# A change to a kernel

A Trainium2 kernel in raw Bass. Each change is traced through the code before it is run; then its result is given, and at the end why.

## The inputs

The reference program's inputs, by name, type and shape:

~~~text
x: float32 [2, 2048, 640]
ctx_2048: float32 [2, 77, 1024]
fside_Bx4x4_0: float32 [2, 4, 4]
L0_xattn_w_q: float32 [640, 640]
L0_xattn_w_k: float32 [1024, 640]
L0_xattn_w_v: float32 [1024, 640]
L0_xattn_w_k_ip: float32 [1024, 640]
L0_xattn_w_v_ip: float32 [1024, 640]
L0_xattn_w_out: float32 [640, 640]
L0_xattn_b_out: float32 [640]
~~~

## The kernel

This version passes the check below.

~~~python
from contextlib import ExitStack
import concourse.bass as bass
from concourse import mybir
F32 = mybir.dt.float32
F32R = mybir.dt.float32r
ALU = mybir.AluOpType
ACT = mybir.ActivationFunctionType
AX_X = mybir.AxisListType.X
P = 128
BATCH, SEQ, D, C = 2, 2048, 640, 1024
HEADS, DH = 20, 32
DUMMY, IP = 4, 4
TOKENS = 77
TEXT = TOKENS - DUMMY - IP
IMG = DUMMY + IP
IMG_PAD = 32
CTX_COLS = 2 * TEXT + IMG_PAD
BOXES = 4
GRID_W, GRID_H = 64, 32
NEG = -10000.0
SCALE = float(DH) ** -0.5
KD = D // P
KC = C // P
SQ = 32
KEYS = 96
KB = KEYS // SQ
QB = P // SQ
HG = P // DH
GW = HG * TOKENS
W = 512
QT = W // P
TILES = SEQ // W
UNITS = BATCH * TILES * KD
AHEAD_Q, AHEAD_S = 2, 1
LATE = KD - 2
K_SLOTS, V_SLOTS, AHEAD_K = 2, 3, 2
V_SLOT, V_ROUND = (0, 1, 2, 0, 2), (0, 0, 0, 1, 1)
V_OLD = {3: 0, 4: 2}
X_JOBS = {0: (0, 1, 2), 1: (3, 4)}
WO_JOBS = {4: (0, 1), 6: (2,), 7: (3,), 8: (4,)}
BEHIND_OUT = KD + 1
def xattn_kernel(nc, x, ctx, bbox, grid, eye, w_q, w_k, w_v, w_k_ip, w_v_ip, w_out, b_out, out):
    es = ExitStack()
    at = {}
    top = [-(-nc.sbuf_base // 32) * 32]
    def sb(name, shape, dt=F32):
        at[name] = top[0]
        n = 4
        for s in shape[1:]:
            n *= s
        top[0] += -(-n // 32) * 32
        assert top[0] <= nc.sbuf_usable_end, (name, top[0], nc.sbuf_usable_end)
        return nc.alloc_sbuf_tensor_at(name, shape, dt, offset=at[name])
    def over(name, owner, shape, offset=0):
        return nc.alloc_sbuf_tensor_at(name, shape, F32, offset=at[owner] + offset)
    def sem(name):
        return es.enter_context(nc.semaphore(name))
    with es:
        stage = sb("stage", [P, KD, D])
        x_hi = sb("x_hi", [P, BATCH, KD, W], F32R)
        x_lo = sb("x_lo", [P, BATCH, KD, W], F32R)
        wq_hi = sb("wq_hi", [P, KD, D], F32R)
        wq_lo = sb("wq_lo", [P, KD, D], F32R)
        wo_hi = sb("wo_hi", [P, KD, D], F32R)
        wo_lo = sb("wo_lo", [P, KD, D], F32R)
        k = sb("k", [P, BATCH, KD, TOKENS])
        v = sb("v", [P, BATCH * KB, D])
        q = sb("q", [P, 2, W])
        prob = sb("prob", [P, 2, QT * HG, KEYS])
        prob_t = sb("prob_t", [P, 2, QT * HG, KEYS])
        o_hi = sb("o_hi", [P, BATCH, KD, W], F32R)
        o_lo = sb("o_lo", [P, BATCH, KD, W], F32R)
        eye_sb = sb("eye_sb", [P, P + BATCH * (KEYS - TEXT)])
        ident = eye_sb[:, 0:P]
        fold = eye_sb[:, P:P + BATCH * (KEYS - TEXT)].rearrange("p (b n) -> p b n", b=BATCH)
        vt = sb("vt", [P, BATCH * KB, QB, SQ])
        mask = sb("mask", [P, BATCH, TILES, QT, IMG])
        bias = sb("bias", [P, KD])
        box = sb("box", [P, BATCH, BOXES, 4])
        grid_sb = sb("grid_sb", [P, 1 + TILES * QT])
        text_max = sb("text_max", [P, 2, QT, HG])
        img_max = sb("img_max", [P, 2, QT, HG])
        den = sb("den", [P, 2, 2, QT * HG])
        rden = sb("rden", [P, 2, 2, QT * HG])
        scratch = sb("scratch", [P, BATCH * TILES * QT * (2 * BOXES + 1) + 2 * BATCH * BOXES])
        img_part = sb("img_part", [P, 2, P])
        res = sb("res", [P, 2, W])
        half = KD * W * 4
        x0_raw = over("x0_raw", "o_lo", [P, KD, W])
        wk_raw = over("wk_raw", "o_hi", [P, K_SLOTS, KC, P], half)
        wki_raw = over("wki_raw", "o_lo", [P, K_SLOTS, KC, P], half)
        wv_raw = over("wv_raw", "wo_hi", [P, V_SLOTS, KC, P])
        wvi_raw = over("wvi_raw", "wo_lo", [P, V_SLOTS, KC, P])
        ctx_sb = over("ctx_sb", "res", [P, KC, CTX_COLS])
        assert at["res"] + KC * CTX_COLS * 4 <= nc.sbuf_usable_end
        ps = es.enter_context(nc.psum_tensor("ps", [P, 8, 512], F32))
        Q_BANK, OUT_BANK, SPARE_BANK = 4, 5, 6
        LAST_BANKS = [Q_BANK, SPARE_BANK, OUT_BANK, 0, 1]
        O_COL = 320
        o_blocks = ps[:, 0:QB, O_COL:O_COL + QT * SQ].rearrange("p a (n r) -> p n a r", r=SQ)
        V_BANK, PART_COL = 6, 256
        K_BANKS = [5, 7, 5, 5, 5]
        k_places = [ps[:, bank, 0:BATCH * TOKENS].rearrange("p (b n) -> p b n", b=BATCH) for bank in K_BANKS]
        v_place = ps[:, V_BANK, 0:BATCH * KEYS].rearrange("p (b n) -> p b n", b=BATCH)
        v_turned = ps[:, V_BANK:V_BANK + 2, :].rearrange("p b (k n) -> p (b k) n", n=P)[:, 2:2 + BATCH * KB, :]
        stage_loaded = [sem(f"stage_loaded{k}") for k in range(KD)]
        stage_hi = sem("stage_hi")
        stage_lo = sem("stage_lo")
        x0_loaded = [sem(f"x0_loaded{k}") for k in range(KD)]
        x0_hi = sem("x0_hi")
        x0_lo = sem("x0_lo")
        grid_loaded = sem("grid_loaded")
        eye_loaded = sem("eye_loaded")
        bias_loaded = sem("bias_loaded")
        ctx_loaded = sem("ctx_loaded")
        wk_loaded = [sem(f"wk_loaded{s}") for s in range(K_SLOTS)]
        wki_loaded = [sem(f"wki_loaded{s}") for s in range(K_SLOTS)]
        wv_loaded = [sem(f"wv_loaded{s}") for s in range(V_SLOTS)]
        wvi_loaded = [sem(f"wvi_loaded{s}") for s in range(V_SLOTS)]
        k_part_made = sem("k_part_made")
        k_part_copied = sem("k_part_copied")
        v_part_made = sem("v_part_made")
        v_part_copied = sem("v_part_copied")
        mask_step = sem("mask_step")
        kt_made = sem("kt_made")
        k_copied = sem("k_copied")
        vt_made = sem("vt_made")
        vt_copied = sem("vt_copied")
        v_made = sem("v_made")
        v_copied = sem("v_copied")
        q_made = sem("q_made")
        q_copied = sem("q_copied")
        scores_made = sem("scores_made")
        scores_used = sem("scores_used")
        text_max_done = sem("text_max_done")
        img_max_done = sem("img_max_done")
        shifted = sem("shifted")
        exp_done = sem("exp_done")
        sums_done = sem("sums_done")
        rden_done = sem("rden_done")
        prob_done = sem("prob_done")
        turned = sem("turned")
        o_made = sem("o_made")
        o_hi_done = sem("o_hi_done")
        o_lo_done = sem("o_lo_done")
        out_made = sem("out_made")
        res_loaded = [sem(f"res_loaded{k}") for k in range(2)]
        late_loaded = [sem(f"late_loaded{k}") for k in range(LATE)]
        finished = sem("finished")
        stored = [sem(f"stored{k}") for k in range(2)]
        def place(c):
            return (c // KD) % BATCH, c // (BATCH * KD), c % KD
        def turns(prologue, step, epilogue):
            prologue()
            for c in range(UNITS):
                step(c)
            epilogue()
        def exists(c):
            return 0 <= c < UNITS
        def is_early(c):
            return c < KD
        def is_late(c):
            return c >= UNITS - LATE
        def out_tile(c):
            if is_late(c):
                k = c - (UNITS - LATE)
                return stage[:, k, 0:W], late_loaded[k], 16
            return res[:, c % 2, :], res_loaded[c % 2], 16 * (c // 2 + 1)
        def step_jobs(c):
            if c in WO_JOBS:
                jobs = [("w_out", g) for g in WO_JOBS[c]]
            else:
                jobs = []
            first = c - c % KD + KD
            return [("x", first + k) for k in X_JOBS.get(c % KD, ()) if exists(first + k)] + jobs
        JOBS = [("w_q", g) for g in range(KD)] + [j for c in range(UNITS) for j in step_jobs(c)]
        NUMBER = {job: n for n, job in enumerate(JOBS)}
        block = es.enter_context(nc.Block())
        @block.sync
        def _(sp):
            def load(job):
                what, n = job
                src, width = {"w_q": (w_q, D), "w_out": (w_out, D), "x": (x, W)}[what]
                number = NUMBER[job]
                if number >= KD:
                    sp.wait_ge(stage_lo, number - KD + 1)
                sp.dma_start(stage[:, number % KD, 0:width], src[n]).then_inc(stage_loaded[number % KD], 16)
            def load_k(g, dst, src, loaded):
                if g >= K_SLOTS:
                    sp.wait_ge(kt_made, g - K_SLOTS + 1)
                sp.dma_start(dst[:, g % K_SLOTS, :, :], src[g]).then_inc(loaded[g % K_SLOTS], 16)
            def load_v(g, dst, src, loaded):
                if g in V_OLD:
                    sp.wait_ge(vt_made, V_OLD[g] + 1)
                sp.dma_start(dst[:, V_SLOT[g], :, :], src[g]).then_inc(loaded[V_SLOT[g]], 16)
            def residual(c):
                tile, loaded, _ = out_tile(c)
                if c < 2:
                    sp.wait_ge(vt_made, KD)
                elif is_late(c):
                    sp.wait_ge(stage_lo, len(JOBS))
                else:
                    sp.wait_ge(stored[c % 2], 16 * (c // 2))
                sp.dma_start(tile, x[c]).then_inc(loaded, 16)
            def store(c):
                sp.wait_ge(finished, c + 1)
                sp.dma_start(out[c], out_tile(c)[0]).then_inc(stored[c % 2], 16)
            def prologue():
                load(("w_q", 0))
                for kt in range(KD):
                    sp.dma_start(x0_raw[:, kt, :], x[kt]).then_inc(x0_loaded[kt], 16)
                sp.dma_start(ctx_sb[:, :, :], ctx).then_inc(ctx_loaded, 16)
                load_k(0, wk_raw, w_k, wk_loaded)
                sp.dma_start(grid_sb[:, :], grid).then_inc(grid_loaded, 16)
                sp.dma_start(box[:, :, :, :], bbox).then_inc(grid_loaded, 16)
                sp.dma_start(eye_sb[:, :], eye).then_inc(eye_loaded, 16)
                load_k(0, wki_raw, w_k_ip, wki_loaded)
                load(("w_q", 1))
                load_k(1, wk_raw, w_k, wk_loaded)
                load_k(1, wki_raw, w_k_ip, wki_loaded)
                load(("w_q", 2))
                load_k(2, wk_raw, w_k, wk_loaded)
                load_k(2, wki_raw, w_k_ip, wki_loaded)
                load(("w_q", 3))
                load_v(0, wv_raw, w_v, wv_loaded)
                load_v(0, wvi_raw, w_v_ip, wvi_loaded)
                load(("w_q", 4))
                load_k(3, wk_raw, w_k, wk_loaded)
                load_k(3, wki_raw, w_k_ip, wki_loaded)
                for job in step_jobs(0):
                    load(job)
                load_v(1, wv_raw, w_v, wv_loaded)
                load_v(1, wvi_raw, w_v_ip, wvi_loaded)
                load_k(4, wk_raw, w_k, wk_loaded)
                load_k(4, wki_raw, w_k_ip, wki_loaded)
                for job in step_jobs(1):
                    load(job)
                sp.dma_start(bias[:, :], b_out).then_inc(bias_loaded, 16)
                for g in range(2, KD):
                    load_v(g, wv_raw, w_v, wv_loaded)
                    load_v(g, wvi_raw, w_v_ip, wvi_loaded)
            def step(c):
                if c >= 2:
                    for job in step_jobs(c):
                        load(job)
                if exists(c - BEHIND_OUT + 1):
                    residual(c - BEHIND_OUT + 1)
                if exists(c - BEHIND_OUT):
                    store(c - BEHIND_OUT)
            def epilogue():
                residual(UNITS - BEHIND_OUT + 1)
                store(UNITS - BEHIND_OUT)
                for c in range(UNITS - BEHIND_OUT + 2, UNITS):
                    residual(c)
                for c in range(UNITS - BEHIND_OUT + 1, UNITS):
                    store(c)
                for k in range(2):
                    sp.wait_ge(stored[k], 16 * (UNITS // 2))
            turns(prologue, step, epilogue)
        @block.gpsimd
        def _(pool):
            def low(job):
                what, n = job
                slot = stage[:, NUMBER[job] % KD, :]
                pool.wait_ge(stage_hi, NUMBER[job] + 1)
                if what == "x":
                    b, _, kt = place(n)
                    nc.gpsimd.tensor_tensor(x_lo[:, b, kt, :], slot[:, 0:W], x_hi[:, b, kt, :].bitcast(F32),
                                            ALU.subtract).then_inc(stage_lo, 1)
                else:
                    hi, lo = {"w_q": (wq_hi, wq_lo), "w_out": (wo_hi, wo_lo)}[what]
                    nc.gpsimd.tensor_tensor(lo[:, n, :], slot, hi[:, n, :].bitcast(F32), ALU.subtract).then_inc(stage_lo, 1)
            def prologue():
                pool.wait_ge(stage_lo, 1)
                for g in range(1, 3):
                    low(("w_q", g))
            def step(c):
                par = c % 2
                pool.wait_ge(rden_done, c + 1)
                e = prob[:, par, :, :]
                nc.gpsimd.tensor_tensor(e[:, :, 0:TEXT], e[:, :, 0:TEXT],
                                        rden[:, par, 0, :].unsqueeze(2).to_broadcast([P, QT * HG, TEXT]), ALU.mult)
                nc.gpsimd.tensor_tensor(e[:, :, TEXT:TOKENS], e[:, :, TEXT:TOKENS],
                                        rden[:, par, 1, :].unsqueeze(2).to_broadcast([P, QT * HG, IMG]),
                                        ALU.mult).then_inc(prob_done, 1)
                if c < 2:
                    low(("w_q", 3 + c))
                if exists(c - 1):
                    for job in step_jobs(c - 1):
                        low(job)
            turns(prologue, step, lambda: None)
        @block.scalar
        def _(act):
            def high(job):
                what, n = job
                number = NUMBER[job]
                slot = stage[:, number % KD, :]
                act.wait_ge(stage_loaded[number % KD], 16 * (number // KD + 1))
                if what == "x":
                    b, _, kt = place(n)
                    if n >= 2 * KD:
                        act.wait_ge(q_made, (n // KD - 1) * KD)
                    nc.scalar.activation(x_hi[:, b, kt, :], slot[:, 0:W], ACT.Copy).then_inc(stage_hi, 1)
                else:
                    hi = {"w_q": wq_hi, "w_out": wo_hi}[what]
                    nc.scalar.activation(hi[:, n, :], slot, ACT.Copy).then_inc(stage_hi, 1)
            def copy_q(c):
                act.wait_ge(q_made, c + 1)
                if c >= 2:
                    act.wait_ge(scores_made, c - 1)
                nc.scalar.activation(q[:, c % 2, :], ps[:, Q_BANK, :], ACT.Copy, scale=SCALE).then_inc(q_copied, 1)
            def exp(c):
                act.wait_ge(shifted, c + 1)
                nc.scalar.activation(prob[:, c % 2, :, 0:TOKENS], prob[:, c % 2, :, 0:TOKENS], ACT.Exp).then_inc(exp_done, 1)
            def copy_k_part(g):
                act.wait_ge(k_part_made, g + 1)
                nc.scalar.activation(img_part[:, 0, :], ps[:, K_BANKS[g], PART_COL:PART_COL + P], ACT.Copy).then_inc(k_part_copied, 1)
            def copy_v_part(g):
                act.wait_ge(v_part_made, g + 1)
                nc.scalar.activation(img_part[:, 1, :], ps[:, V_BANK, PART_COL:PART_COL + P], ACT.Copy).then_inc(v_part_copied, 1)
            def copy_k(g):
                act.wait_ge(kt_made, g + 1)
                nc.scalar.activation(k[:, :, g, :], k_places[g], ACT.Copy).then_inc(k_copied, 1)
            def copy_vt(g):
                act.wait_ge(vt_made, g + 1)
                if g > 0:
                    act.wait_ge(v_made, g)
                nc.scalar.activation(vt[:, :, :, :], v_place.rearrange("p b (k r) -> p (b k) r", r=SQ)
                                     .unsqueeze(2).to_broadcast([P, BATCH * KB, QB, SQ]), ACT.Copy).then_inc(vt_copied, 1)
            def copy_v(g):
                act.wait_ge(v_made, g + 1)
                nc.scalar.activation(v[:, :, P * g:P * g + P], v_turned, ACT.Copy).then_inc(v_copied, 1)
            def o_high(c):
                b, t, g = place(c)
                act.wait_ge(o_made, c + 1)
                if c >= 2 * KD:
                    act.wait_ge(out_made, (c // KD - 1) * KD)
                nc.scalar.activation(o_hi[:, b, g, :].rearrange("p (n a r) -> p n a r", a=QB, r=SQ), o_blocks,
                                     ACT.Copy).then_inc(o_hi_done, 1)
            def prologue():
                high(("w_q", 0))
                for kt in range(KD):
                    act.wait_ge(x0_loaded[kt], 16)
                    nc.scalar.activation(x_hi[:, 0, kt, :], x0_raw[:, kt, :], ACT.Copy).then_inc(x0_hi, 1)
                copy_q(0)
                copy_k_part(0)
                copy_k(0)
                high(("w_q", 1))
                high(("w_q", 2))
                copy_q(1)
                copy_k_part(1)
                exp(0)
                copy_k(1)
                copy_k_part(2)
                high(("w_q", 3))
            def step(c):
                if c <= KD:
                    if c + AHEAD_K < KD:
                        copy_k(c + AHEAD_K)
                    if c > 0:
                        copy_v_part(c - 1)
                        copy_vt(c - 1)
                    exp(c + AHEAD_S)
                    if c > 0:
                        copy_v(c - 1)
                    copy_q(c + AHEAD_Q)
                    if c > 0:
                        o_high(c - 1)
                    if c + AHEAD_K + 1 < KD:
                        copy_k_part(c + AHEAD_K + 1)
                elif exists(c + AHEAD_Q):
                    copy_q(c + AHEAD_Q)
                    o_high(c - 1)
                    exp(c + AHEAD_S)
                else:
                    if exists(c + AHEAD_S):
                        exp(c + AHEAD_S)
                    o_high(c - 1)
                if c == 0:
                    high(("w_q", 4))
                for job in step_jobs(c):
                    high(job)
            turns(prologue, step, lambda: o_high(UNITS - 1))
        @block.vector
        def _(dve):
            def shift_text(c):
                b, t, g = place(c)
                par = c % 2
                s = ps[:, 0:HG, 0:GW].rearrange("p h (q k) -> p q h k", k=TOKENS)
                e = prob[:, par, :, :].rearrange("p (q h) k -> p q h k", h=HG)
                dve.wait_ge(scores_made, c + 1)
                nc.vector.tensor_reduce(text_max[:, par, :, :], s[:, :, :, 0:TEXT], AX_X, ALU.max).then_inc(text_max_done, 1)
                if c >= 2:
                    dve.wait_ge(turned, c - 1)
                nc.vector.tensor_tensor(e[:, :, :, TEXT:TOKENS], s[:, :, :, TEXT:TOKENS],
                                        mask[:, b, t, :, :].unsqueeze(2).to_broadcast([P, QT, HG, IMG]), ALU.add)
                dve.wait_ge(text_max_done, c + 1)
                nc.vector.tensor_tensor(e[:, :, :, 0:TEXT], s[:, :, :, 0:TEXT],
                                        text_max[:, par, :, :].unsqueeze(3).to_broadcast([P, QT, HG, TEXT]),
                                        ALU.subtract).then_inc(scores_used, 1)
            def shift_img(c):
                par = c % 2
                e = prob[:, par, :, TEXT:TOKENS]
                m = img_max[:, par, :, :].rearrange("p q h -> p (q h)")
                dve.wait_ge(scores_used, c + 1)
                nc.vector.tensor_reduce(m, e, AX_X, ALU.max).then_inc(img_max_done, 1)
                dve.wait_ge(img_max_done, c + 1)
                nc.vector.tensor_tensor(e, e, m.unsqueeze(2).to_broadcast([P, QT * HG, IMG]),
                                        ALU.subtract).then_inc(shifted, 1)
            def sums(c):
                par = c % 2
                e = prob[:, par, :, :]
                dve.wait_ge(exp_done, c + 1)
                nc.vector.tensor_reduce(den[:, par, 0, :], e[:, :, 0:TEXT], AX_X, ALU.add)
                nc.vector.tensor_reduce(den[:, par, 1, :], e[:, :, TEXT:TOKENS], AX_X, ALU.add).then_inc(sums_done, 1)
                dve.wait_ge(sums_done, c + 1)
                if c >= 2:
                    dve.wait_ge(prob_done, c - 1)
                nc.vector.reciprocal(rden[:, par, :, :], den[:, par, :, :]).then_inc(rden_done, 1)
            def turn(c):
                dve.wait_ge(prob_done, c + 1)
                if c >= 2:
                    dve.wait_ge(o_made, c - 1)
                nc.vector.transpose(prob_t[:, c % 2, :, :].rearrange("p n k -> p (n k)"),
                                    prob[:, c % 2, :, :].rearrange("p n k -> p (n k)")).then_inc(turned, 1)
            def o_low(c):
                b, t, g = place(c)
                dve.wait_ge(o_hi_done, c + 1)
                nc.vector.tensor_tensor(o_lo[:, b, g, :].rearrange("p (n a r) -> p n a r", a=QB, r=SQ), o_blocks,
                                        o_hi[:, b, g, :].bitcast(F32).rearrange("p (n a r) -> p n a r", a=QB, r=SQ),
                                        ALU.subtract).then_inc(o_lo_done, 1)
            def finish(c, bank=OUT_BANK):
                tile, loaded, n = out_tile(c)
                dve.wait_ge(out_made, c + 1)
                dve.wait_ge(loaded, n)
                if c == 0:
                    dve.wait_ge(bias_loaded, 16)
                nc.vector.scalar_tensor_tensor(out=tile, in0=ps[:, bank, :],
                                               scalar=bias[:, c % KD:c % KD + 1], in1=tile,
                                               op0=ALU.add, op1=ALU.add).then_inc(finished, 1)
            def masks():
                steps = [0]
                def then(ins):
                    steps[0] += 1
                    ins.then_inc(mask_step, 1)
                    dve.wait_ge(mask_step, steps[0])
                blocks = [P, BATCH, TILES * QT, BOXES]
                gx = grid_sb[:, 0:1]
                gy = grid_sb[:, 1:].unsqueeze(1).unsqueeze(3).to_broadcast(blocks)
                cells = BATCH * TILES * QT
                inside = scratch[:, 0:cells * BOXES].rearrange("p (b t m) -> p b t m", b=BATCH, m=BOXES)
                test = scratch[:, cells * BOXES:2 * cells * BOXES].rearrange("p (b t m) -> p b t m", b=BATCH, m=BOXES)
                any_in = scratch[:, 2 * cells * BOXES:2 * cells * BOXES + cells].rearrange("p (b t) -> p b t", b=BATCH)
                in_x = scratch[:, 2 * cells * BOXES + cells:].rearrange("p (s b m) -> p s b m", s=2, b=BATCH)
                edge = [box[:, :, :, k] for k in range(4)]
                m = mask[:, :, :, :, :].rearrange("p b t q k -> p b (t q) k")
                dve.wait_ge(grid_loaded, 32)
                nc.vector.tensor_scalar(in_x[:, 0], edge[0], gx, None, ALU.is_le)
                nc.vector.tensor_scalar(in_x[:, 1], edge[2], gx, None, ALU.is_ge)
                nc.vector.tensor_tensor(inside, gy, edge[1].unsqueeze(2).to_broadcast(blocks), ALU.is_ge)
                then(nc.vector.tensor_tensor(test, gy, edge[3].unsqueeze(2).to_broadcast(blocks), ALU.is_le))
                nc.vector.tensor_tensor(in_x[:, 0], in_x[:, 0], in_x[:, 1], ALU.mult)
                then(nc.vector.tensor_tensor(inside, inside, test, ALU.mult))
                then(nc.vector.tensor_tensor(inside, inside, in_x[:, 0].unsqueeze(2).to_broadcast(blocks), ALU.mult))
                nc.vector.tensor_scalar(m[:, :, :, DUMMY:IMG], inside, -NEG, NEG, ALU.mult, ALU.add)
                then(nc.vector.tensor_reduce(any_in, inside, AX_X, ALU.max))
                then(nc.vector.tensor_scalar(m[:, :, :, 0:DUMMY], any_in.unsqueeze(3).to_broadcast([P, BATCH, TILES * QT, DUMMY]),
                                             NEG, None, ALU.mult))
            def prologue():
                nc.vector.memset(prob[:, :, :, TOKENS:KEYS], 0.0)
                dve.wait_ge(stage_hi, 1)
                nc.vector.tensor_tensor(wq_lo[:, 0, :], stage[:, 0, :], wq_hi[:, 0, :].bitcast(F32),
                                        ALU.subtract).then_inc(stage_lo, 1)
                for kt in range(KD):
                    dve.wait_ge(x0_hi, kt + 1)
                    nc.vector.tensor_tensor(x_lo[:, 0, kt, :], x0_raw[:, kt, :], x_hi[:, 0, kt, :].bitcast(F32),
                                            ALU.subtract).then_inc(x0_lo, 1)
                masks()
                shift_text(0)
                shift_img(0)
                sums(0)
            def step(c):
                late = c >= UNITS - AHEAD_Q
                if exists(c + AHEAD_S):
                    shift_text(c + AHEAD_S)
                    shift_img(c + AHEAD_S)
                if late:
                    finish(c - BEHIND_OUT)
                if c == UNITS - 1:
                    o_low(c - 1)
                turn(c)
                if (late or c <= KD) and exists(c + AHEAD_S):
                    sums(c + AHEAD_S)
                if exists(c - 1) and c < UNITS - 1:
                    o_low(c - 1)
                if exists(c + AHEAD_S) and not late and c > KD:
                    sums(c + AHEAD_S)
                if exists(c - BEHIND_OUT) and not late:
                    finish(c - BEHIND_OUT)
            def epilogue():
                finish(UNITS - BEHIND_OUT)
                o_low(UNITS - 1)
                for c in range(UNITS - KD, UNITS):
                    finish(c, LAST_BANKS[c % KD])
            turns(prologue, step, epilogue)
        @block.tensor
        def _(pe):
            whole = range(3 * KD)
            def product(bank, w_hi, w_lo, m_hi, m_lo, b, g, n):
                kt = n // 3
                w, m = ((w_hi, m_hi), (w_hi, m_lo), (w_lo, m_hi))[n % 3]
                return nc.tensor.matmul(ps[:, bank, :], w[:, g, P * kt:P * kt + P], m[:, b, kt, :],
                                        start=(n == 0), stop=(n == 3 * KD - 1))
            def make_q(c, part):
                b, t, g = place(c)
                for n in part:
                    if n == 0:
                        if c >= 1:
                            pe.wait_ge(q_copied, c)
                        if c < KD:
                            pe.wait_ge(stage_lo, NUMBER[("w_q", c)] + 1)
                        elif g == 0:
                            pe.wait_ge(stage_lo, NUMBER[("x", c + KD - 1)] + 1)
                    if c == 0 and n % 3 == 0:
                        pe.wait_ge(x0_lo, n // 3 + 1)
                    last = product(Q_BANK, wq_hi, wq_lo, x_hi, x_lo, b, g, n)
                    if n == 3 * KD - 1:
                        last.then_inc(q_made, 1)
            def make_scores(c):
                b, t, g = place(c)
                pe.wait_ge(q_copied, c + 1)
                if c < KD:
                    pe.wait_ge(k_copied, c + 1)
                if c >= 3:
                    pe.wait_ge(o_lo_done, c - 2)
                if c >= 1:
                    pe.wait_ge(scores_used, c)
                for n in range(QT):
                    for j in range(HG):
                        rows = slice(DH * j, DH * j + DH)
                        for half in range(2):
                            at = P // 2 * half
                            last = nc.tensor.matmul(ps[at:at + P // 2, j, TOKENS * n:TOKENS * n + TOKENS],
                                                    q[rows, c % 2, P * n + at:P * n + at + P // 2],
                                                    k[rows, b, g, :], start=True, stop=True)
                last.then_inc(scores_made, 1)
            def make_o(c):
                b, t, g = place(c)
                pe.wait_ge(turned, c + 1)
                if c < KD:
                    pe.wait_ge(v_copied, c + 1)
                if exists(c + 2):
                    pe.wait_ge(scores_used, c + 3)
                if c >= 1:
                    pe.wait_ge(o_lo_done, c)
                for kb in range(KB):
                    for a in range(QB):
                        rows = slice(SQ * a, SQ * a + SQ)
                        p_t = prob_t[rows, c % 2, :, SQ * kb:SQ * kb + SQ].rearrange("p (n h) r -> p n h r", h=HG)
                        for j in range(HG):
                            last = nc.tensor.matmul(ps[DH * j:DH * j + DH, a, O_COL:O_COL + QT * SQ],
                                                    v[rows, KB * b + kb, P * g + DH * j:P * g + DH * j + DH], p_t[:, :, j, :],
                                                    start=(kb == 0), stop=(kb == KB - 1))
                last.then_inc(o_made, 1)
            def make_out(c):
                b, t, g = place(c)
                if g == 0:
                    pe.wait_ge(o_lo_done, c + KD)
                if c < KD:
                    pe.wait_ge(stage_lo, NUMBER[("w_out", g)] + 1)
                if c >= 1:
                    pe.wait_ge(finished, c)
                for n in whole:
                    last = product(OUT_BANK, wo_hi, wo_lo, o_hi, o_lo, b, g, n)
                last.then_inc(out_made, 1)
            def make_last(g, kts):
                pe.wait_ge(o_lo_done, UNITS - KD + kts[-1] + 1)
                for n in whole[3 * kts[0]:3 * kts[-1] + 3]:
                    last = product(LAST_BANKS[g], wo_hi, wo_lo, o_hi, o_lo, BATCH - 1, g, n)
                if kts[-1] == KD - 1:
                    last.then_inc(out_made, 1)
            def text_part(dst, raw, kts=range(KC)):
                for kt in kts:
                    text = ctx_sb[:, kt, 0:BATCH * TEXT].rearrange("p (b n) -> p b n", b=BATCH)
                    nc.tensor.matmul(dst[:, :, 0:TEXT], raw[:, kt, :], text, start=(kt == 0), stop=(kt == KC - 1))
            def image_part(bank, raw, made):
                for kt in range(KC):
                    rows = slice(IMG_PAD * (kt % 4), IMG_PAD * (kt % 4) + IMG_PAD)
                    last = nc.tensor.matmul(ps[rows, bank, PART_COL:PART_COL + P], ctx_sb[:, kt, BATCH * TEXT:CTX_COLS],
                                            raw[:, kt, :], start=(kt < 4), stop=(kt >= 4))
                last.then_inc(made, 1)
            def k_text(g, kts=range(KC)):
                pe.wait_ge(wk_loaded[g % K_SLOTS], 16 * (g // K_SLOTS + 1))
                if g >= 2:
                    pe.wait_ge(k_copied, g if g > 2 else 1)
                text_part(k_places[g], wk_raw[:, g % K_SLOTS, :, :], kts)
            def k_image(g):
                pe.wait_ge(wki_loaded[g % K_SLOTS], 16 * (g // K_SLOTS + 1))
                image_part(K_BANKS[g], wki_raw[:, g % K_SLOTS, :, :], k_part_made)
            def k_fold(g):
                if g == 0:
                    pe.wait_ge(eye_loaded, 16)
                pe.wait_ge(k_part_copied, g + 1)
                nc.tensor.matmul(k_places[g][:, :, TEXT:TOKENS], img_part[:, 0, :], fold[:, :, 0:IMG],
                                 start=True, stop=True).then_inc(kt_made, 1)
            def v_text(g):
                pe.wait_ge(wv_loaded[V_SLOT[g]], 16 * (V_ROUND[g] + 1))
                if g >= 1:
                    pe.wait_ge(v_copied, g)
                text_part(v_place, wv_raw[:, V_SLOT[g], :, :])
            def v_image(g):
                pe.wait_ge(wvi_loaded[V_SLOT[g]], 16 * (V_ROUND[g] + 1))
                image_part(V_BANK, wvi_raw[:, V_SLOT[g], :, :], v_part_made)
            def v_fold(g):
                pe.wait_ge(v_part_copied, g + 1)
                nc.tensor.matmul(v_place[:, :, TEXT:KEYS], img_part[:, 1, :], fold, start=True, stop=True).then_inc(vt_made, 1)
            def v_turn(g):
                pe.wait_ge(vt_copied, g + 1)
                for n in range(BATCH * KB):
                    last = nc.tensor.transpose(v_turned[:, n, :], vt[:, n, :, :].rearrange("p a r -> p (a r)"), ident)
                last.then_inc(v_made, 1)
            def prologue():
                make_q(0, whole)
                pe.wait_ge(ctx_loaded, 16)
                k_text(0)
                k_image(0)
                k_fold(0)
                make_scores(0)
                k_text(1)
                make_q(1, whole[0:6])
                k_image(1)
                make_q(1, whole[6:15])
                k_text(2)
                k_fold(1)
                k_image(2)
            def early_step(c):
                make_scores(c + AHEAD_S)
                if c + AHEAD_K < KD:
                    k_fold(c + AHEAD_K)
                if c == 0:
                    make_q(c + AHEAD_Q, whole)
                else:
                    if c < 3:
                        v_text(c - 1)
                    v_image(c - 1)
                    make_q(c + AHEAD_Q, whole[0:4])
                    v_fold(c - 1)
                    make_q(c + AHEAD_Q, whole[4:9])
                    v_turn(c - 1)
                    if c < KD:
                        make_q(c + AHEAD_Q, whole[9:15])
                        make_o(c - 1)
                    else:
                        make_q(c + AHEAD_Q, whole[9:12])
                        make_o(c - 1)
                        make_q(c + AHEAD_Q, whole[12:15])
                if c < 2:
                    k_text(c + AHEAD_K + 1)
                    k_image(c + AHEAD_K + 1)
                elif c < KD:
                    v_text(c)
            def late_step(c):
                if exists(c + AHEAD_S):
                    make_scores(c + AHEAD_S)
                make_out(c - BEHIND_OUT)
                make_o(c - 1)
                if c == UNITS - 1:
                    make_out(c - BEHIND_OUT + 1)
                    make_o(c)
            def step(c):
                if c <= KD:
                    early_step(c)
                elif c >= UNITS - AHEAD_Q:
                    late_step(c)
                else:
                    make_scores(c + AHEAD_S)
                    make_q(c + AHEAD_Q, whole)
                    make_o(c - 1)
                    if exists(c - BEHIND_OUT):
                        make_out(c - BEHIND_OUT)
            def epilogue():
                for g in range(2):
                    make_last(g, range(0, KD - 1))
                pe.wait_ge(finished, UNITS - KD)
                make_last(2, range(0, KD - 1))
                for g in range(3):
                    make_last(g, range(KD - 1, KD))
                for g in range(3, KD):
                    make_last(g, range(0, KD))
            turns(prologue, step, epilogue)
def kernel(x, ctx_2048, fside_Bx4x4_0, L0_xattn_w_q, L0_xattn_w_k, L0_xattn_w_v, L0_xattn_w_k_ip,
           L0_xattn_w_v_ip, L0_xattn_w_out, L0_xattn_b_out):
    import numpy as np
    import concourse.bacc as bacc
    from concourse.bass_utils import run_bass_kernel_spmd
    xs = np.arange(GRID_W, dtype=np.float32) / np.float32(GRID_W - 1)
    ys = np.arange(GRID_H, dtype=np.float32) / np.float32(GRID_H - 1)
    p = np.arange(P)
    blocks = np.arange(TILES * QT)
    grid = np.concatenate([xs[p % GRID_W][:, None], ys[2 * blocks[None, :] + p[:, None] // GRID_W]], axis=1)
    def blocks_of(w):
        return np.asarray(w).reshape(-1, P, KD, P).transpose(2, 1, 0, 3).reshape(KD, P, -1)
    tokens = np.asarray(ctx_2048).reshape(BATCH, TOKENS, KC, P).transpose(3, 2, 0, 1)
    text = tokens[:, :, :, 0:TEXT].reshape(P, KC, BATCH * TEXT)
    fold = np.zeros((P, BATCH, KEYS - TEXT))
    fold[:, :, 0:IMG] = ((p % IMG_PAD)[:, None] == np.arange(BATCH * IMG)).reshape(P, BATCH, IMG)
    image = tokens[:, :, :, TEXT:].reshape(P, KC, BATCH * IMG)
    arrays = {
        "x": np.asarray(x).reshape(BATCH, TILES, W, KD, P).transpose(1, 0, 3, 4, 2).reshape(UNITS, P, W),
        "ctx": np.concatenate([text, image, np.zeros((P, KC, IMG_PAD - BATCH * IMG), np.float32)], axis=2),
        "bbox": np.broadcast_to(np.asarray(fside_Bx4x4_0)[None], (P, BATCH, BOXES, 4)),
        "grid": grid,
        "eye": np.concatenate([np.eye(P), fold.reshape(P, -1)], axis=1).astype(np.float32),
        "w_q": blocks_of(L0_xattn_w_q), "w_k": blocks_of(L0_xattn_w_k), "w_v": blocks_of(L0_xattn_w_v),
        "w_k_ip": blocks_of(L0_xattn_w_k_ip), "w_v_ip": blocks_of(L0_xattn_w_v_ip), "w_out": blocks_of(L0_xattn_w_out),
        "b_out": np.asarray(L0_xattn_b_out).reshape(KD, P).T,
    }
    arrays = {k: np.ascontiguousarray(a) for k, a in arrays.items()}
    nc = bacc.Bacc("TRN2", target_bir_lowering=False, num_devices=1)
    args = {k: nc.dram_tensor(f"in_{k}", a.shape, F32, kind="ExternalInput").ap() for k, a in arrays.items()}
    out = nc.dram_tensor("out_tiles", (UNITS, P, W), F32, kind="ExternalOutput").ap()
    xattn_kernel(nc, **args, out=out)
    r = run_bass_kernel_spmd(nc, [{f"in_{k}": a for k, a in arrays.items()}], core_ids=[0])
    got = np.asarray(r.results[0]["out_tiles"])
    return np.ascontiguousarray(got.reshape(TILES, BATCH, KD, P, W).transpose(1, 0, 4, 2, 3).reshape(BATCH, SEQ, D))
~~~

## The check

Each version is built for the chip and then run in the instruction-level simulator with its race detector on. The run must end, and the outputs must be finite and agree with the reference within bounds. A version can fail by a data race, a semaphore race, a deadlock, NaN or inf, wrong values, a read of memory that it has not written, or a refusal by the build. The simulator fills memory that was never written with NaN and refuses most reads of bytes that still belong to an earlier tile.

## Change 1, to the kernel above

~~~diff
--- before.py
+++ after.py
@@ -94,10 +94,13 @@
         ctx_sb = over("ctx_sb", "res", [P, KC, CTX_COLS])
         assert at["res"] + KC * CTX_COLS * 4 <= nc.sbuf_usable_end
         ps = es.enter_context(nc.psum_tensor("ps", [P, 8, 512], F32))
-        Q_BANK, OUT_BANK, SPARE_BANK = 4, 5, 6
-        LAST_BANKS = [Q_BANK, SPARE_BANK, OUT_BANK, 0, 1]
+        Q_BANK, OUT_BANK = 4, 5
+        LAST_BANKS = [6, 7, Q_BANK, OUT_BANK, 0]
         O_COL = 320
-        o_blocks = ps[:, 0:QB, O_COL:O_COL + QT * SQ].rearrange("p a (n r) -> p n a r", r=SQ)
+        o_apart = ps[:, 0:QB, O_COL:O_COL + QT * SQ].rearrange("p a (n r) -> p n a r", r=SQ)
+        O_BANK = 6
+        o_pair = ps[:, O_BANK:O_BANK + 2, 0:2 * QT * SQ]
+        o_joined = o_pair.rearrange("p b (n s r) -> p n b (s r)", s=2, r=SQ)
         V_BANK, PART_COL = 6, 256
         K_BANKS = [5, 7, 5, 5, 5]
         k_places = [ps[:, bank, 0:BATCH * TOKENS].rearrange("p (b n) -> p b n", b=BATCH) for bank in K_BANKS]
@@ -161,6 +164,15 @@
             return c < KD
         def is_late(c):
             return c >= UNITS - LATE
+        def is_apart(c):
+            return c < KD or c >= UNITS - AHEAD_Q
+        def o_views(c, o):
+            b, t, g = place(c)
+            if is_apart(c):
+                return o_apart, o[:, b, g, :].rearrange("p (n a r) -> p n a r", a=QB, r=SQ)
+            return o_joined, o[:, b, g, :].rearrange("p (n b q) -> p n b q", b=2, q=2 * SQ)
+        def out_bank(c):
+            return Q_BANK if c == UNITS - BEHIND_OUT - 1 else OUT_BANK
         def out_tile(c):
             if is_late(c):
                 k = c - (UNITS - LATE)
@@ -335,8 +347,8 @@
                 act.wait_ge(o_made, c + 1)
                 if c >= 2 * KD:
                     act.wait_ge(out_made, (c // KD - 1) * KD)
-                nc.scalar.activation(o_hi[:, b, g, :].rearrange("p (n a r) -> p n a r", a=QB, r=SQ), o_blocks,
-                                     ACT.Copy).then_inc(o_hi_done, 1)
+                src, dst = o_views(c, o_hi)
+                nc.scalar.activation(dst, src, ACT.Copy).then_inc(o_hi_done, 1)
             def prologue():
                 high(("w_q", 0))
                 for kt in range(KD):
@@ -360,22 +372,23 @@
                     if c > 0:
                         copy_v_part(c - 1)
                         copy_vt(c - 1)
+                        copy_v(c - 1)
                     exp(c + AHEAD_S)
-                    if c > 0:
-                        copy_v(c - 1)
                     copy_q(c + AHEAD_Q)
                     if c > 0:
                         o_high(c - 1)
                     if c + AHEAD_K + 1 < KD:
                         copy_k_part(c + AHEAD_K + 1)
-                elif exists(c + AHEAD_Q):
+                elif c == KD + 1:
                     copy_q(c + AHEAD_Q)
                     o_high(c - 1)
                     exp(c + AHEAD_S)
                 else:
+                    o_high(c - 1)
                     if exists(c + AHEAD_S):
                         exp(c + AHEAD_S)
-                    o_high(c - 1)
+                    if exists(c + AHEAD_Q):
+                        copy_q(c + AHEAD_Q)
                 if c == 0:
                     high(("w_q", 4))
                 for job in step_jobs(c):
@@ -424,17 +437,18 @@
                 nc.vector.transpose(prob_t[:, c % 2, :, :].rearrange("p n k -> p (n k)"),
                                     prob[:, c % 2, :, :].rearrange("p n k -> p (n k)")).then_inc(turned, 1)
             def o_low(c):
-                b, t, g = place(c)
                 dve.wait_ge(o_hi_done, c + 1)
-                nc.vector.tensor_tensor(o_lo[:, b, g, :].rearrange("p (n a r) -> p n a r", a=QB, r=SQ), o_blocks,
-                                        o_hi[:, b, g, :].bitcast(F32).rearrange("p (n a r) -> p n a r", a=QB, r=SQ),
-                                        ALU.subtract).then_inc(o_lo_done, 1)
-            def finish(c, bank=OUT_BANK):
+                src, dst = o_views(c, o_lo)
+                _, hi = o_views(c, o_hi)
+                nc.vector.tensor_tensor(dst, src, hi.bitcast(F32), ALU.subtract).then_inc(o_lo_done, 1)
+            def finish(c, bank=None):
                 tile, loaded, n = out_tile(c)
                 dve.wait_ge(out_made, c + 1)
                 dve.wait_ge(loaded, n)
                 if c == 0:
                     dve.wait_ge(bias_loaded, 16)
+                if bank is None:
+                    bank = out_bank(c)
                 nc.vector.scalar_tensor_tensor(out=tile, in0=ps[:, bank, :],
                                                scalar=bias[:, c % KD:c % KD + 1], in1=tile,
                                                op0=ALU.add, op1=ALU.add).then_inc(finished, 1)
@@ -480,22 +494,20 @@
                 shift_img(0)
                 sums(0)
             def step(c):
-                late = c >= UNITS - AHEAD_Q
                 if exists(c + AHEAD_S):
                     shift_text(c + AHEAD_S)
                     shift_img(c + AHEAD_S)
-                if late:
+                if c == UNITS - 1:
                     finish(c - BEHIND_OUT)
-                if c == UNITS - 1:
+                turn(c)
+                if c <= KD or c == UNITS - AHEAD_Q:
+                    sums(c + AHEAD_S)
+                if c == UNITS - AHEAD_Q:
+                    finish(c - BEHIND_OUT)
+                if exists(c - 1):
                     o_low(c - 1)
-                turn(c)
-                if (late or c <= KD) and exists(c + AHEAD_S):
+                if KD < c < UNITS - AHEAD_Q:
                     sums(c + AHEAD_S)
-                if exists(c - 1) and c < UNITS - 1:
-                    o_low(c - 1)
-                if exists(c + AHEAD_S) and not late and c > KD:
-                    sums(c + AHEAD_S)
-                if exists(c - BEHIND_OUT) and not late:
                     finish(c - BEHIND_OUT)
             def epilogue():
                 finish(UNITS - BEHIND_OUT)
@@ -526,41 +538,64 @@
                     last = product(Q_BANK, wq_hi, wq_lo, x_hi, x_lo, b, g, n)
                     if n == 3 * KD - 1:
                         last.then_inc(q_made, 1)
-            def make_scores(c):
+            def score(c, n, j, half):
                 b, t, g = place(c)
+                rows = slice(DH * j, DH * j + DH)
+                at = P // 2 * half
+                return nc.tensor.matmul(ps[at:at + P // 2, j, TOKENS * n:TOKENS * n + TOKENS],
+                                        q[rows, c % 2, P * n + at:P * n + at + P // 2], k[rows, b, g, :], start=True, stop=True)
+            def value(c, kb, a, j):
+                b, t, g = place(c)
+                rows = slice(SQ * a, SQ * a + SQ)
+                p_t = prob_t[rows, c % 2, :, SQ * kb:SQ * kb + SQ].rearrange("p (n h) r -> p n h r", h=HG)
+                if is_apart(c):
+                    dst = ps[DH * j:DH * j + DH, a, O_COL:O_COL + QT * SQ]
+                else:
+                    dst = ps[DH * j:DH * j + DH, O_BANK + a // 2, 0:2 * QT * SQ].rearrange(
+                        "p (n s r) -> p n s r", s=2, r=SQ)[:, :, a % 2, :]
+                return nc.tensor.matmul(dst, v[rows, KB * b + kb, P * g + DH * j:P * g + DH * j + DH], p_t[:, :, j, :],
+                                        start=(kb == 0), stop=(kb == KB - 1))
+            def scores_ready(c):
                 pe.wait_ge(q_copied, c + 1)
                 if c < KD:
                     pe.wait_ge(k_copied, c + 1)
-                if c >= 3:
+                if 3 <= c <= KD + 2:
                     pe.wait_ge(o_lo_done, c - 2)
                 if c >= 1:
                     pe.wait_ge(scores_used, c)
-                for n in range(QT):
-                    for j in range(HG):
-                        rows = slice(DH * j, DH * j + DH)
-                        for half in range(2):
-                            at = P // 2 * half
-                            last = nc.tensor.matmul(ps[at:at + P // 2, j, TOKENS * n:TOKENS * n + TOKENS],
-                                                    q[rows, c % 2, P * n + at:P * n + at + P // 2],
-                                                    k[rows, b, g, :], start=True, stop=True)
-                last.then_inc(scores_made, 1)
-            def make_o(c):
-                b, t, g = place(c)
+            def values_ready(c):
                 pe.wait_ge(turned, c + 1)
                 if c < KD:
                     pe.wait_ge(v_copied, c + 1)
+                if c >= 1:
+                    pe.wait_ge(o_lo_done, c)
+            def make_scores(c):
+                scores_ready(c)
+                for n in range(QT):
+                    for j in range(HG):
+                        for half in range(2):
+                            last = score(c, n, j, half)
+                last.then_inc(scores_made, 1)
+            def make_o(c):
+                values_ready(c)
                 if exists(c + 2):
                     pe.wait_ge(scores_used, c + 3)
-                if c >= 1:
-                    pe.wait_ge(o_lo_done, c)
                 for kb in range(KB):
                     for a in range(QB):
-                        rows = slice(SQ * a, SQ * a + SQ)
-                        p_t = prob_t[rows, c % 2, :, SQ * kb:SQ * kb + SQ].rearrange("p (n h) r -> p n h r", h=HG)
                         for j in range(HG):
-                            last = nc.tensor.matmul(ps[DH * j:DH * j + DH, a, O_COL:O_COL + QT * SQ],
-                                                    v[rows, KB * b + kb, P * g + DH * j:P * g + DH * j + DH], p_t[:, :, j, :],
-                                                    start=(kb == 0), stop=(kb == KB - 1))
+                            last = value(c, kb, a, j)
+                last.then_inc(o_made, 1)
+            def make_o_and_scores(c, s):
+                values_ready(c)
+                for kb in range(KB):
+                    for a in (0, 2):
+                        for j in range(HG):
+                            value(c, kb, a, j)
+                make_scores(s)
+                for kb in range(KB):
+                    for a in (1, 3):
+                        for j in range(HG):
+                            last = value(c, kb, a, j)
                 last.then_inc(o_made, 1)
             def make_out(c):
                 b, t, g = place(c)
@@ -568,10 +603,12 @@
                     pe.wait_ge(o_lo_done, c + KD)
                 if c < KD:
                     pe.wait_ge(stage_lo, NUMBER[("w_out", g)] + 1)
-                if c >= 1:
-                    pe.wait_ge(finished, c)
+                if out_bank(c) == Q_BANK:
+                    pe.wait_ge(q_copied, UNITS)
+                elif c >= 1:
+                    pe.wait_ge(finished, c if out_bank(c - 1) == OUT_BANK else c - 1)
                 for n in whole:
-                    last = product(OUT_BANK, wo_hi, wo_lo, o_hi, o_lo, b, g, n)
+                    last = product(out_bank(c), wo_hi, wo_lo, o_hi, o_lo, b, g, n)
                 last.then_inc(out_made, 1)
             def make_last(g, kts):
                 pe.wait_ge(o_lo_done, UNITS - KD + kts[-1] + 1)
@@ -647,13 +684,8 @@
                     v_fold(c - 1)
                     make_q(c + AHEAD_Q, whole[4:9])
                     v_turn(c - 1)
-                    if c < KD:
-                        make_q(c + AHEAD_Q, whole[9:15])
-                        make_o(c - 1)
-                    else:
-                        make_q(c + AHEAD_Q, whole[9:12])
-                        make_o(c - 1)
-                        make_q(c + AHEAD_Q, whole[12:15])
+                    make_q(c + AHEAD_Q, whole[9:15])
+                    make_o(c - 1)
                 if c < 2:
                     k_text(c + AHEAD_K + 1)
                     k_image(c + AHEAD_K + 1)
@@ -661,10 +693,11 @@
                     v_text(c)
             def late_step(c):
                 if exists(c + AHEAD_S):
-                    make_scores(c + AHEAD_S)
-                make_out(c - BEHIND_OUT)
-                make_o(c - 1)
-                if c == UNITS - 1:
+                    make_o_and_scores(c - 1, c + AHEAD_S)
+                    make_out(c - BEHIND_OUT)
+                else:
+                    make_out(c - BEHIND_OUT)
+                    make_o(c - 1)
                     make_out(c - BEHIND_OUT + 1)
                     make_o(c)
             def step(c):
@@ -673,18 +706,20 @@
                 elif c >= UNITS - AHEAD_Q:
                     late_step(c)
                 else:
-                    make_scores(c + AHEAD_S)
-                    make_q(c + AHEAD_Q, whole)
-                    make_o(c - 1)
-                    if exists(c - BEHIND_OUT):
-                        make_out(c - BEHIND_OUT)
+                    if c == KD + 1:
+                        make_q(c + AHEAD_Q, whole)
+                    make_o_and_scores(c - 1, c + AHEAD_S)
+                    if c > KD + 1:
+                        make_q(c + AHEAD_Q, whole)
+                    make_out(c - BEHIND_OUT)
             def epilogue():
                 for g in range(2):
                     make_last(g, range(0, KD - 1))
-                pe.wait_ge(finished, UNITS - KD)
+                pe.wait_ge(finished, UNITS - KD - 1)
                 make_last(2, range(0, KD - 1))
                 for g in range(3):
                     make_last(g, range(KD - 1, KD))
+                pe.wait_ge(finished, UNITS - KD)
                 for g in range(3, KD):
                     make_last(g, range(0, KD))
             turns(prologue, step, epilogue)
~~~

### Trace

1. The hunks, in order.
 - Banks: `SPARE_BANK` goes, `LAST_BANKS = [6, 7, 4, 5, 0]`, and `o_apart` (banks 0-3, columns 320-447) is joined by `o_joined` (banks 6-7, columns 0-255).
 - Helpers: `is_apart` (units 0-4, 38, 39), `o_views`, and `out_bank` (bank 4 for unit 33).
 - ACT: `o_high` uses the views, `copy_v` moves before `exp`, and from step 7 the order is o_high, exp, copy_q.
 - DVE: `o_low` and `finish` use the helpers, and `step` is reordered.
 - PE: `score`, `value` and the two ready functions are factored out. The `o_lo_done` wait in scores is limited to units 3-7. `make_o_and_scores` is new.
 - PE: `make_out` gets new waits, `make_q`'s last early part moves before `make_o`, and late_step, step and the epilogue are reordered.

2. Shapes. UNITS=40. `value` writes column n*64 + s*32 + r in bank 6 + a//2, with s=a%2. `o_joined` reads [P,4,2,64], and the destination `(n b q)` puts it at n*128 + b*64 + s*32 + r = n*128 + 32a + r. That equals the old `(n a r)` layout. Each operand has three free dims, and 256 fp32 stay inside a bank. The destination [32,4,32] matches `p_t[:, :, j, :]`. The bitcast goes between 4-byte types. The layout is correct.

3. Do accumulation groups in one bank clear each other? The Trainium skill's PSUM page says `first_mm` clears bits of the whole bank in the written quadrants. In bank 6, quadrant j, group a=0 runs kb 0..2 to its end before a=1 starts, because the second pass follows `make_scores`. Bank 7 does the same with 2 and 3. The scores' starts clear only banks 0-3, where no O group is open: `make_o_and_scores` sees c-1 = 5..37 only, all joined. Units 0-4, 38 and 39 go through `make_o`, with no score inside. Closed.

4. Do different row tiles write one bank together? That page forbids it. In the first pass row tile 0 writes bank 6 and row tile 2 writes bank 7; the second pass has tiles 1 and 3. Between them stand 32 score matmuls to banks 0-3, bank j from row tile j, and matmuls complete in program order. Apart units keep bank a with row tile a. No overlap follows.

5. First use of banks 6-7 by O is unit 5, at PE step 6. The old reader is `copy_v(4)`. `values_ready(5)` has no v_copied wait, but `make_o(4)` earlier on PE waited `v_copied` 5, and `o_lo_done` 5 follows it too. Later, value(c) waits `o_lo_done` c, so o_low(c-1), itself behind `o_hi_done`, has finished reading. Closed by `pe.wait_ge(o_lo_done, c)`.

6. Is the removed score wait needed? The last early apart unit is 4. scores(7) waits `o_lo_done` 5, which covers its readers. scores(8..39) meet only O in banks 6-7. Apart unit 38 is written after all scores. Does `make_o(38)` hit DVE's read of scores 39? DVE step 38 runs shift_text(39), shift_img(39) with `wait_ge(scores_used, 40)`, then turn(38); PE waits `turned` 39. That read is complete.

7. Early ACT order. In step c (1..5) `copy_v(c-1)` waits `v_made` c. PE reaches v_turn(c-1) after make_scores(c+1), k_fold(c+2) and nine matmuls of make_q(c+2). Do any of these need exp(c+1), now behind copy_v? make_scores(c+1) needs scores_used c+1, k_copied c+2 and o_lo_done c-1, from steps up to c-1. make_q(3) needs w_q 3, lowered by Pool step 0. make_q(4) needs Pool step 1, hence sums(1). make_q(5) at PE step 3 needs stage_lo 10, from Pool step 2, hence sums(2) in DVE step 1 and exp(2) in ACT step 1. None waits on the current exp, so no cycle.

8. Step 6. PE makes q 8 first (q_copied 8 from ACT step 5). ACT's `c == KD + 1` branch does copy_q(8) first, with scores_made 7 from PE step 5. Then values 5 and scores 7 (q_copied 8) run, ACT does o_high(5) and exp(7), and make_out(0) follows. It moves on.

9. A middle step, c=20. PE needs turned 20 and o_lo_done 19: DVE step 19 has turn(19) and o_low(18), fed by ACT step 19's first item o_high(18), fed by PE step 19. scores(21) needs q_copied 22, since `scores_ready(21)` waits 22, reached by copy_q(21) in ACT step 19. scores_used 21 comes from DVE step 19. make_q(22) waits q_copied 22. copy_q(22) in ACT step 20 needs scores_made 21, PE step 19. make_out(14) waits finished 14, DVE step 19. All come from earlier steps.

10. Counts on DVE. sums: 0 in the prologue, 1-6 in steps 0-5, 7-38 in steps 6-37, 39 in step 38. o_low: 0-38 in steps 1-39, then 39. finish: 0-31, 32 in step 38, 33 in step 39, 34-39 in the epilogue. None is lost or doubled. Step 38's order turn(38), sums(39), finish(32), o_low(37) needs exp(39), behind o_high(37), behind o_made 38, all in PE step 38 without that o_low.

11. Bank 4 for out 33. PE step 39 waits `q_copied` 40, so copy_q(39) has read bank 4. finish(33) reads bank 4 through `out_bank`. make_out(34) uses bank 5 and waits finished 33, so finish(32) is done. DVE step 39 runs finish(33), turn(39), o_low(38); PE's make_o(38) needs turned 39 and o_lo_done 38, both from step 38. make_o(39) needs turned 40 and o_lo_done 39, reached after make_o(38). No cycle.

12. Epilogue. make_last(0) and (1) wait o_lo_done 39, so banks 6-7 (last O unit 37) are free. Bank 4 waits finished 34, after finish(33). Their kt 4 parts wait o_lo_done 40. Bank 5 waits finished 35, after finish(34), which needs out_made 35. Bank 0 held unit 39's O, read before o_lo_done 40. finish uses the same `LAST_BANKS`. No restart falls in a bank with an open group.

13. Overlays and semaphores. o_high(c) for c >= 10 waits out_made (c//5-1)*5; o_high(10) in ACT step 11 needs 5, made in PE step 10. wo_hi writes still follow vt_made through copy_vt. Each semaphore keeps its single incrementing queue as before, and `stage_lo` is untouched.

14. Forecast: nothing found fails. The riskiest new access is the split accumulation of O in banks 6 and 7 around the scores. It is closed by finishing a=0,2 before a=1,3 starts and by the `o_lo_done` wait in `values_ready`.

Verdict before the run: it passes the check (chance of passing: 90 in 100).

### Result

The version failed with a data race.

~~~text
PsumBankConflict: PSUM bank conflict (core 0): PE WRITE(ps) and the earlier PE WRITE(ps) both use PSUM bank 6, partitions 0-31, and nothing orders them: the earlier instruction is PE instruction #816 and engine PE is only synchronized with PE instructions through #784. PSUM collision: two Tensor Engine matmuls from different row tiles (stationary operands at SBUF partitions 0 and 32, tiling mode 32x32) write the same PSUM bank quadrant (partitions 0-31 and 0-31) without ordering. The PE array runs different row tiles of one tiling mode concurrently; on trn2 this is NRT error 1004 (PSUM_COLLISION) at 4 or more fp32 columns per matmul and silently wrong sums at 1-2 columns.
Prior Instruction I-2986 :  PE Matmult out=[dt.float32@ps_set+3072:[[4096, 32], [64, 4], [1, 32]]] in=[dt.float32@prob_t_60_set+1600:[[3072, 32], [384, 4], [1, 32]], dt.float32@v_57_set+3200:[[3840, 32], [1, 32]]] start_tensor_calc=False stop_tensor_calc=True tile_size=(32, 32) tile_position=(0, 0) 
Current Instruction I-3029 :  PE Matmult out=[dt.float32@ps_set+3104:[[4096, 32], [64, 4], [1, 32]]] in=[dt.float32@prob_t_60_set+99840:[[3072, 32], [384, 4], [1, 32]], dt.float32@v_57_set+124800:[[3840, 32], [1, 32]]] start_tensor_calc=True stop_tensor_calc=False tile_size=(32, 32) tile_position=(32, 0) 
~~~

## Trying a fix

Trace step 4 weighed this hazard and let program order close it. The earlier matmul is unit 5's `value(5, 2, 0, 0)`, row tile 0, PE #816; the current one is `value(5, 0, 1, 0)`, row tile 32, in the same bank 6 quadrant. The stated reach, PE #784, fits `make_o(4)`'s last matmul, 32 matmuls back, reached through `pe.wait_ge(o_lo_done, c)`. The 32 score matmuls between add distance and no wait. The change set this off by sending `a // 2` pairs to one bank; before it, bank a took only row tile a. Bank 7 has the same slip with a=2 and a=3, in every unit 5 to 37. A repair that keeps these pairs in one bank must let PE see the first pass complete before the second starts. A semaphore on the first pass's last matmul, awaited after `make_scores(s)`, covers both banks and keeps the scores between the halves.

~~~diff
--- before.py
+++ after.py
@@ -144,4 +144,5 @@
         prob_done = sem("prob_done")
         turned = sem("turned")
+        o_half_made = sem("o_half_made")
         o_made = sem("o_made")
         o_hi_done = sem("o_hi_done")
@@ -591,6 +592,8 @@
                     for a in (0, 2):
                         for j in range(HG):
-                            value(c, kb, a, j)
+                            last = value(c, kb, a, j)
+                last.then_inc(o_half_made, 1)
                 make_scores(s)
+                pe.wait_ge(o_half_made, c - KD + 1)
                 for kb in range(KB):
                     for a in (1, 3):
~~~

Matmuls complete in program order, so the increment covers all 24 of the first pass, and the wait puts row tiles 32 and 96 behind row tiles 0 and 64. Units 5 to 37 come once each in order, so `c - KD + 1` runs from 1 to 33, and each next increment follows the previous wait. PE waits only on work already issued, so no cycle arises. One semaphore is added. The remaining risk is a fault in the reordered ends that this one hid. Chance of passing: 90 in 100.

The patched version passed the check.

The pass confirms that the added wait removes the conflict in units 5 to 37, banks 6 and 7 together; it was not run on a chip. It cures the fault. Given up is the freedom of PE to start the second pass before the first completes. The cause's "add distance and no wait" is false: `scores_ready` waits on `q_copied` and `scores_used`, and for unit 7 on `o_lo_done`, but never on this first pass.

## Why change 1 failed

The deciding rule is in the message and on the Trainium skill's PSUM page: different row tiles of one tiling mode may not write one bank quadrant without software ordering. Before the change, the bank index of an O or score write matched its row tile, which protected these lines.

Chip harm is unclear and not run: the page measured errors for such writes, but here 39 matmuls stand between, and the skill's TensorE page says matmuls start and end in program order.

The trace in hindsight. Step 4 went wrong. It asked the right question, named row tiles 0 and 1 in bank 6, then closed with "Between them stand 32 score matmuls to banks 0-3" and "matmuls complete in program order". It assumed that completion order and distance serve as ordering. The PSUM page it leaned on quotes the vendor that it is "up to software to ensure synchronization between them", and the failing `make_o_and_scores` has no semaphore that the first pass increments. Asking which increment follows a=0 and is waited for before a=1 would have shown the gap, and that increment and wait are what the patched version adds.

Step 14 repeats the error: it calls the split accumulation closed by finishing a=0,2 before a=1,3 starts, but nothing made the second pass wait for the first, and the `o_lo_done` wait in `values_ready` stands before both passes.

Step 13 also misstates that each semaphore has one incrementing queue: `stage_lo` is raised by DVE and then Pool, handed over by `pool.wait_ge(stage_lo, 1)`. That is harmless. The counts in steps 10 and 12 hold on recount.

To carry over. When a change lets TensorE matmuls from different row tiles of one tiling mode write one PSUM bank quadrant, look for an explicit drain between the two tiles' writes, or for an increment on the first tile's last write, or on a later matmul, that a wait before the second tile's writes depends on, directly or through other engines; intervening matmuls and program order do not count as that ordering for the check.
